# Sharing the low-digit one-hots of the edge count between VectorE and ScalarE, and reordering the attention pipeline's steps on ScalarE, VectorE and TensorE

A Trainium2 kernel in raw Bass, reviewed for correctness before it was run.

## The reference

~~~python
import numpy as np
import jax
import jax.numpy as jnp
def _softmax(x, axis=-1):
    return jax.nn.softmax(x, axis=axis)
def _gelu(x):
    return jax.nn.gelu(x, approximate=True)
def _silu(x):
    return jax.nn.silu(x)
def _sigmoid(x):
    return jax.nn.sigmoid(x)
def _layernorm(x, axis=-1, eps=1e-05):
    m = jnp.mean(x, axis=axis, keepdims=True)
    v = jnp.var(x, axis=axis, keepdims=True)
    return (x - m) / jnp.sqrt(v + eps)
def _scatter_add(tgt, idx, src, axis=0):
    return tgt.at[idx].add(src)
def _segment_sum(src, seg, n):
    return jax.ops.segment_sum(src, seg, n)
kernel_name = 'mk_gnn_ffn_d1_gnn_r32_6e684d'
def setup_inputs(seed: int=0):
    np.random.seed(seed)
    _w = jnp.asarray
    def _rec_inputs():
        import jax
        import jax.numpy as jnp
        _gk = jax.random.key(seed)
        x = -0.0003713 + 1 * jax.random.normal(jax.random.fold_in(_gk, 1), (3125, 256), jnp.float32)
        src = jax.random.randint(jax.random.fold_in(_gk, 2), (50000,), 0, 3125, jnp.int32)
        dst = jax.random.randint(jax.random.fold_in(_gk, 3), (50000,), 0, 3125, jnp.int32)
        _o = jnp.argsort(dst, stable=True)
        src = src[_o]
        dst = dst[_o]
        edge_attr_18 = 0.00023367 + 0.999922 * jax.random.normal(jax.random.fold_in(_gk, 11), (50000, 18), jnp.float32)
        return (x, src, dst, edge_attr_18)
    x, src, dst, edge_attr_18 = _rec_inputs()
    def _L0_gnn_setup():
        import jax, jax.numpy as jnp
        import numpy as np
        N, E = (50000, 25000)
        DIM, H, D = (256, 16, 8)
        DH = D * H
        IN_RPE = 18
        SCALE = D ** (-0.5)
        EPS = 1e-16
        def _segment_softmax(compat, s, num_nodes):
            m = jax.ops.segment_max(compat, s, num_segments=num_nodes)
            ex = jnp.exp(compat - m[s])
            den = jax.ops.segment_sum(ex, s, num_segments=num_nodes)
            return ex / (den[s] + EPS)
        key = jax.random.key(seed)
        ks = jax.random.split(key, 10)
        x = jax.random.normal(ks[0], (N, DIM), dtype=jnp.float32)
        edge_index = jax.random.randint(ks[1], (2, E), 0, N, dtype=jnp.int64)
        edge_attr = jax.random.normal(ks[2], (E, IN_RPE), dtype=jnp.float32)
        Wqkv = jax.random.normal(ks[3], (DIM, 2 * DH + DIM), dtype=jnp.float32) * DIM ** (-0.5)
        bqkv = jnp.zeros((2 * DH + DIM,), dtype=jnp.float32)
        Wk_rpe = jax.random.normal(ks[4], (IN_RPE, DH), dtype=jnp.float32) * IN_RPE ** (-0.5)
        bk_rpe = jnp.zeros((DH,), dtype=jnp.float32)
        Wq_rpe = jax.random.normal(ks[5], (IN_RPE, DH), dtype=jnp.float32) * IN_RPE ** (-0.5)
        bq_rpe = jnp.zeros((DH,), dtype=jnp.float32)
        return {'x': x, 'edge_index': edge_index, 'edge_attr': edge_attr, 'Wqkv': Wqkv, 'bqkv': bqkv, 'Wk_rpe': Wk_rpe, 'bk_rpe': bk_rpe, 'Wq_rpe': Wq_rpe, 'bq_rpe': bq_rpe}
    _L0_gnn_all = _L0_gnn_setup()
    _L0_gnn_in = {k: v for k, v in _L0_gnn_all.items() if k in ('Wqkv', 'bqkv', 'Wk_rpe', 'bk_rpe', 'Wq_rpe', 'bq_rpe')}
    del _L0_gnn_all
    def _L0_ffn_setup():
        import jax, jax.numpy as jnp
        import numpy as np
        B, S, D = (8, 128, 256)
        H = 4 * D
        CAPACITY = 0.5
        key = jax.random.key(seed)
        ks = jax.random.split(key, 6)
        x = jax.random.normal(ks[0], (B, S, D), dtype=jnp.float32)
        attention_mask = jnp.zeros((B, 1, 1, S), dtype=jnp.float32)
        wr = jax.random.normal(ks[1], (D, 1), dtype=jnp.float32) * 0.02
        br = jnp.zeros((1,), dtype=jnp.float32)
        w1 = jax.random.normal(ks[2], (D, H), dtype=jnp.float32) * 0.02
        b1 = jnp.zeros((H,), dtype=jnp.float32)
        w2 = jax.random.normal(ks[3], (H, D), dtype=jnp.float32) * 0.02
        b2 = jnp.zeros((D,), dtype=jnp.float32)
        return {'x': x, 'attention_mask': attention_mask, 'wr': wr, 'br': br, 'w1': w1, 'b1': b1, 'w2': w2, 'b2': b2}
    _L0_ffn_all = _L0_ffn_setup()
    _L0_ffn_in = {k: v for k, v in _L0_ffn_all.items() if k in ('attention_mask', 'wr', 'br', 'w1', 'b1', 'w2', 'b2')}
    del _L0_ffn_all
    return {'x': x, 'src': src, 'dst': dst, 'edge_attr_18': edge_attr_18, 'L0_gnn_Wqkv': _L0_gnn_in['Wqkv'], 'L0_gnn_bqkv': _L0_gnn_in['bqkv'], 'L0_gnn_Wk_rpe': _L0_gnn_in['Wk_rpe'], 'L0_gnn_bk_rpe': _L0_gnn_in['bk_rpe'], 'L0_gnn_Wq_rpe': _L0_gnn_in['Wq_rpe'], 'L0_gnn_bq_rpe': _L0_gnn_in['bq_rpe'], 'L0_ffn_attention_mask': _L0_ffn_in['attention_mask'], 'L0_ffn_wr': _L0_ffn_in['wr'], 'L0_ffn_br': _L0_ffn_in['br'], 'L0_ffn_w1': _L0_ffn_in['w1'], 'L0_ffn_b1': _L0_ffn_in['b1'], 'L0_ffn_w2': _L0_ffn_in['w2'], 'L0_ffn_b2': _L0_ffn_in['b2']}
def reference(x, src, dst, edge_attr_18, L0_gnn_Wqkv, L0_gnn_bqkv, L0_gnn_Wk_rpe, L0_gnn_bk_rpe, L0_gnn_Wq_rpe, L0_gnn_bq_rpe, L0_ffn_attention_mask, L0_ffn_wr, L0_ffn_br, L0_ffn_w1, L0_ffn_b1, L0_ffn_w2, L0_ffn_b2):
    import jax
    import jax.numpy as jnp
    def _L0_gnn_ref(x, edge_index, edge_attr, Wqkv, bqkv, Wk_rpe, bk_rpe, Wq_rpe, bq_rpe):
        import jax, jax.numpy as jnp
        import numpy as np
        N, E = (50000, 25000)
        DIM, H, D = (256, 16, 8)
        DH = D * H
        IN_RPE = 18
        SCALE = D ** (-0.5)
        EPS = 1e-16
        def _segment_softmax(compat, s, num_nodes):
            m = jax.ops.segment_max(compat, s, num_segments=num_nodes)
            ex = jnp.exp(compat - m[s])
            den = jax.ops.segment_sum(ex, s, num_segments=num_nodes)
            return ex / (den[s] + EPS)
        n = x.shape[0]
        e = edge_index.shape[1]
        qkv = x @ Wqkv + bqkv
        q = qkv[:, :DH].reshape(n, H, D)
        k = qkv[:, DH:2 * DH].reshape(n, H, D)
        v = qkv[:, 2 * DH:].reshape(n, H, DIM // H)
        s, t = (edge_index[0], edge_index[1])
        qe = q[s] * SCALE
        ke = k[t]
        ke = ke + (edge_attr @ Wk_rpe + bk_rpe).reshape(e, H, D)
        qe = qe + (edge_attr @ Wq_rpe + bq_rpe).reshape(e, H, D)
        compat = jnp.einsum('ehd,ehd->eh', qe, ke)
        attn = _segment_softmax(compat, s, n)
        msg = (v[t] * attn[..., None]).reshape(e, DIM)
        out = jax.ops.segment_sum(msg, s, num_segments=n)
        return out
    def _L0_ffn_ref(x, attention_mask, wr, br, w1, b1, w2, b2):
        import jax, jax.numpy as jnp
        import numpy as np
        B, S, D = (8, 128, 256)
        H = 4 * D
        CAPACITY = 0.5
        b, s, d = x.shape
        weights = (jnp.einsum('bsd,do->bso', x, wr) + br)[..., 0]
        k = max(1, int(CAPACITY * s))
        kk = k - 1 if k > 1 else 1
        _, idx = jax.lax.top_k(weights, k)
        sel_idx = idx[:, :kk]
        sel = jnp.take_along_axis(x, sel_idx[:, :, None], axis=1)
        h = jax.nn.gelu(jnp.einsum('bkd,dh->bkh', sel, w1) + b1)
        y = jnp.einsum('bkh,hd->bkd', h, w2) + b2
        w_sel = jnp.take_along_axis(weights, sel_idx, axis=1)
        y = y * w_sel[..., None]
        batch_idx = jnp.arange(b)[:, None]
        processed = jnp.zeros_like(x).at[batch_idx, sel_idx].set(y)
        return processed + x
    edge_index = jnp.stack([src, dst])
    x = x + _L0_gnn_ref(_layernorm(x, axis=-1), edge_index, edge_attr_18, L0_gnn_Wqkv, L0_gnn_bqkv, L0_gnn_Wk_rpe, L0_gnn_bk_rpe, L0_gnn_Wq_rpe, L0_gnn_bq_rpe)
    x = x + _L0_ffn_ref(_layernorm(x, axis=-1)[None], L0_ffn_attention_mask, L0_ffn_wr, L0_ffn_br, L0_ffn_w1, L0_ffn_b1, L0_ffn_w2, L0_ffn_b2)[0]
    return x
_drawn_inputs = setup_inputs
def setup_inputs(seed=0):
    import zlib
    import numpy as np
    out = dict(_drawn_inputs(seed))
    spreads = {'L0_gnn_bqkv': (0.0, 0.1),
     'L0_gnn_bk_rpe': (0.0, 0.1),
     'L0_gnn_bq_rpe': (0.0, 0.1),
     'L0_ffn_b1': (0.0, 0.8),
     'L0_ffn_b2': (0.0, 0.8)}
    factors = {'L0_ffn_wr': 4.344, 'L0_ffn_w1': 5.089, 'L0_ffn_w2': 4.731}
    for name, (base, spread) in spreads.items():
        noise = np.random.default_rng([zlib.crc32(name.encode()), seed]).standard_normal(out[name].shape)
        drawn = base * np.exp(spread * noise) if base else spread * noise
        out[name] = jnp.asarray(drawn.astype(out[name].dtype))
    for name, factor in factors.items():
        out[name] = (out[name] * factor).astype(out[name].dtype)
    return out
~~~

## The kernel before

This version passed the check below.

Parts that the change does not touch are left out, as marked.

~~~python
from contextlib import ExitStack
import concourse.bass as bass
from concourse import mybir
F32 = mybir.dt.float32
BF16 = mybir.dt.bfloat16
I32 = mybir.dt.int32
ALU = mybir.AluOpType
ACT = mybir.ActivationFunctionType
AX = mybir.AxisListType
PE_ENGINE = mybir.EngineType.PE
DVE_ENGINE = mybir.EngineType.DVE
NODES, DIM, EDGES, ATTRS = 3125, 256, 50000, 18
HEADS, QK = 16, 128
HEAD_QK = QK // HEADS
HEAD_V = DIM // HEADS
QKV = 2 * QK + DIM
KV = QK + DIM
HIDDEN = 1024
KEPT = NODES // 2 - 1
SCALE = HEAD_QK**-0.5
EPS_LN, EPS_DEN = 1e-5, 1e-16
BIG = 1e30
BN = 125
NB = NODES // BN
EP, EC = 125, EDGES // 125
HALF = 8
STEPS = EC // (2 * HALF)
TILE = 128
SC = 16
NSC = -(-(EDGES // TILE + NB) // SC)
NT = NSC * SC
PARTS = 8
PT = SC // PARTS
BATCH = 4
NBATCH = SC // BATCH
ONE, SRC, LOW, DST, WIDE = ATTRS, ATTRS + 1, ATTRS + 2, ATTRS + 3, ATTRS + 4
VD = HEAD_V + 1
ACCW = HEADS * VD
GCOL = NT // 4
assert NB * BN == NODES and STEPS * 2 * HALF == EC and STEPS == NB and NT == 4 * GCOL
assert PARTS * HEADS == 128
def gnn_ffn_kernel(nc, x, src, dst, attrs, Wqkv, bqkv, Wk, bk, Wq, bq, mask, wr, br, w1, b1, w2, b2, out):
    records = nc.dram_tensor("edge_records", [NT * TILE, WIDE], F32, kind="Internal").ap()
    kv_rows = nc.dram_tensor("kv_rows", [NODES, KV], F32, kind="Internal").ap()
    route_dram = nc.dram_tensor("route_dram", [NODES], F32, kind="Internal").ap()
    with ExitStack() as keep:
        def lasting(name, shape, dt=F32):
            return keep.enter_context(nc.sbuf_tensor(name, shape, dt))
# ... lines 49 to 62 left out
def order_edges(nc, c, x, src, dst, attrs, Wqkv, bqkv, records, kv_rows):
    with ExitStack() as ctx:
        def sb(name, shape, dt=F32):
            return ctx.enter_context(nc.sbuf_tensor(name, shape, dt))
        def sem(name):
            return ctx.enter_context(nc.semaphore(name))
# ... lines 69 to 91 left out
        wqkv_sb = sb("wqkv_sb", [128, 2, QKV])
        ps = [ctx.enter_context(nc.psum_tensor(f"ps_a{i}", [128, 512], F32)) for i in range(8)]
        with ExitStack() as first:
            def sb1(name, shape, dt=F32):
                return first.enter_context(nc.sbuf_tensor(name, shape, dt))
            def sem1(name):
                return first.enter_context(nc.semaphore(name))
            low_hot = sb1("low_hot", [EP, 2, HALF, BN], BF16)
            high_hot = sb1("high_hot", [EP, 2, HALF, NB], BF16)
            edges_in = sem1("edges_in")
            nodes_in = sem1("nodes_in")
            prefilled = sem1("prefilled")
            made = sem1("made")
            digits = sem1("digits")
            hot_ready = sem1("hot_ready")
            counts_ready = sem1("counts_ready")
            table_filled = sem1("table_filled")
            summed = sem1("summed")
            totals_ready = sem1("totals_ready")
            layout_step = sem1("layout_step")
            buckets_ready = sem1("buckets_ready")
            block = first.enter_context(nc.Block())
            @block.sync
            def _(sp):
                sp.dma_start(src_i[:], src.rearrange("(p c) -> p c", c=EC)).then_inc(edges_in, 16)
# ... lines 117 to 119 left out
                sp.dma_start(wqkv_sb[:], Wqkv.rearrange("(k p) n -> p k n", p=128)).then_inc(nodes_in, 16)
                sp.dma_start(bqkv_sb[:], bqkv.rearrange("(a n) -> a n", a=1).broadcast_to([BN, QKV])).then_inc(nodes_in, 16)
                sp.wait_ge(made, 10)
                records_v = records.rearrange("(p a r) w -> a p (r w)", p=128, a=16)
                for a in range(16):
# ... lines 125 to 128 left out
            def _(pool):
                nc.gpsimd.iota(iota_i[:], pattern=[[1, 128]], base=0, channel_multiplier=0).then_inc(made, 1)
                nc.gpsimd.iota(tile_no_i[:], pattern=[[GCOL, 4]], base=0, channel_multiplier=1).then_inc(made, 1)
                nc.gpsimd.memset(c["ident"][:], 0.0).then_inc(made, 1)
                nc.gpsimd.memset(c["ones"][:], 1.0).then_inc(made, 1)
                pool.wait_ge(made, 4)
                nc.gpsimd.affine_select(out=c["ident"][:], in_=c["ident"][:], compare_op=ALU.not_equal, fill=1.0,
                                        base=0, pattern=[[-1, 128]], channel_multiplier=1).then_inc(made, 1)
                nc.gpsimd.affine_select(out=c["below"][:], in_=c["ones"][:], compare_op=ALU.is_gt, fill=0.0,
                                        base=0, pattern=[[-1, 128]], channel_multiplier=1).then_inc(made, 1)
                nc.gpsimd.affine_select(out=c["above"][:], in_=c["ones"][:], compare_op=ALU.is_gt, fill=0.0,
                                        base=0, pattern=[[1, 128]], channel_multiplier=-1).then_inc(made, 1)
                nc.gpsimd.memset(empty[:], 0.0).then_inc(made, 1)
                pool.wait_ge(made, 8)
                nc.gpsimd.memset(empty[:, :, SRC], -1.0).then_inc(made, 1)
                nc.gpsimd.memset(empty[:, :, LOW], -1.0).then_inc(made, 1)
            @block.vector
            def _(dve):
                dve.wait_ge(made, 2)
                nc.vector.tensor_copy(c["iota"][:], iota_i[:]).then_inc(digits, 1)
                nc.vector.tensor_copy(iota_b[:], iota_i[:]).then_inc(digits, 1)
                nc.vector.tensor_copy(tile_no[:], tile_no_i[:]).then_inc(digits, 1)
                nc.vector.memset(table[:, :, 0:1], 0.0).then_inc(digits, 1)
                dve.wait_ge(edges_in, 16)
                nc.vector.tensor_copy(src_f[:], src_i[:]).then_inc(digits, 1)
                dve.wait_ge(digits, 5)
                nc.vector.tensor_scalar(high_i[:], src_f[:], 1.0 / BN, None, ALU.mult).then_inc(digits, 1)
                dve.wait_ge(digits, 6)
                nc.vector.tensor_copy(high_f[:], high_i[:]).then_inc(digits, 1)
                dve.wait_ge(digits, 7)
                nc.vector.scalar_tensor_tensor(low_f[:], high_f[:], -float(BN), src_f[:], ALU.mult, ALU.add).then_inc(digits, 1)
                dve.wait_ge(digits, 8)
                nc.vector.tensor_scalar(fix[:], low_f[:], 0.0, None, ALU.is_lt).then_inc(digits, 1)
                dve.wait_ge(digits, 9)
                nc.vector.tensor_tensor(high_f[:], high_f[:], fix[:], ALU.subtract).then_inc(digits, 1)
                nc.vector.scalar_tensor_tensor(low_f[:], fix[:], float(BN), low_f[:], ALU.mult, ALU.add).then_inc(digits, 1)
                dve.wait_ge(digits, 11)
                nc.vector.tensor_scalar(fix[:], low_f[:], float(BN), None, ALU.is_ge).then_inc(digits, 1)
                dve.wait_ge(digits, 12)
                nc.vector.tensor_tensor(high_f[:], high_f[:], fix[:], ALU.add).then_inc(digits, 1)
                nc.vector.scalar_tensor_tensor(low_f[:], fix[:], -float(BN), low_f[:], ALU.mult, ALU.add).then_inc(digits, 1)
                dve.wait_ge(digits, 14)
                with dve.Fori(0, STEPS) as i:
                    for u in range(2):
                        col = bass.ds(i * (2 * HALF) + u * HALF, HALF)
                        dve.wait_ge(counts_ready, i * 2 + (u + 1))
                        nc.vector.tensor_tensor(low_hot[:, u], iota_b[0:EP, None, 0:BN].broadcast_to([EP, HALF, BN]),
                                                low_f[:, col].unsqueeze(2).broadcast_to([EP, HALF, BN]), ALU.is_equal)
                        nc.vector.tensor_tensor(high_hot[:, u], iota_b[0:EP, None, 0:NB].broadcast_to([EP, HALF, NB]),
                                                high_f[:, col].unsqueeze(2).broadcast_to([EP, HALF, NB]), ALU.is_equal).then_inc(hot_ready, 1)
                dve.wait_ge(table_filled, 2 + 2 * STEPS)
                for b in range(NB):
                    nc.vector.tensor_tensor_scan(table[:, b, 1:], table[:, b, 1:], table[:, b, 1:], 0.0, ALU.add, ALU.max).then_inc(summed, 1)
                dve.wait_ge(totals_ready, 2)
                nc.vector.tensor_scalar(total_i[:], ps[0][0:BN, 0:NB], float(TILE - 1), None, ALU.add).then_inc(layout_step, 1)
                dve.wait_ge(layout_step, 1)
                nc.vector.tensor_scalar(tiles_i[:], total_i[:], 7, None, ALU.logical_shift_right).then_inc(layout_step, 1)
                dve.wait_ge(layout_step, 2)
                nc.vector.tensor_copy(tiles_f[:], tiles_i[:]).then_inc(layout_step, 1)
# ... lines 188 to 191 left out
                nc.vector.tensor_tensor(passed[:], tile_end[0:GCOL, None, :].broadcast_to([GCOL, 4, NB]),
                                        tile_no[:].unsqueeze(2).broadcast_to([GCOL, 4, NB]), ALU.is_le).then_inc(layout_step, 1)
                dve.wait_ge(layout_step, 6)
                nc.vector.scalar_tensor_tensor(base[:], tile_start[:], float(TILE), ps[1][0:BN, 0:NB], ALU.mult, ALU.add).then_inc(layout_step, 1)
                nc.vector.tensor_reduce(bucket_col[:], passed[:], AX.X, ALU.add).then_inc(layout_step, 1)
                dve.wait_ge(layout_step, 8)
                nc.vector.tensor_scalar(bucket_col[:], bucket_col[:], float(NB - 1), None, ALU.min).then_inc(layout_step, 1)
                dve.wait_ge(buckets_ready, 1)
                nc.vector.tensor_copy(c["bucket_of_tile"][:], ps[2][0:1, 0:NT])
            @block.tensor
            def _(pe):
                pe.sem_inc(counts_ready, 2)
                with pe.Fori(0, STEPS) as i:
                    for u in range(2):
                        pe.wait_ge(hot_ready, i * 2 + (u + 1))
                        pe.wait_ge(table_filled, i * 2 + (u + 1))
                        for k in range(HALF):
                            last = nc.tensor.matmul(ps[u][0:BN, k * NB:(k + 1) * NB], low_hot[:, u, k], high_hot[:, u, k], start=True, stop=True)
                        last.then_inc(counts_ready, 1)
                pe.wait_ge(summed, NB)
                pe.wait_ge(made, 7)
                pe.wait_ge(table_filled, 2 + 2 * STEPS)
                nc.tensor.matmul(ps[0][0:BN, 0:NB], c["ones"][0:BN, 0:BN], table[:, :, EC], start=True, stop=True).then_inc(totals_ready, 1)
                nc.tensor.matmul(ps[1][0:BN, 0:NB], c["above"][0:BN, 0:BN], table[:, :, EC], start=True, stop=True).then_inc(totals_ready, 1)
                pe.wait_ge(layout_step, 9)
                for k in range(4):
                    last = nc.tensor.matmul(ps[2][0:1, k * GCOL:(k + 1) * GCOL], bucket_col[:, k:k + 1], c["ident"][0:GCOL, 0:GCOL], start=True, stop=True)
                last.then_inc(buckets_ready, 1)
            @block.scalar
            def _(act):
                act.sem_inc(table_filled, 2)
                with act.Fori(0, STEPS) as i:
                    for u in range(2):
                        act.wait_ge(counts_ready, i * 2 + (u + 3))
                        nc.scalar.activation(table[:, :, bass.ds(i * (2 * HALF) + (u * HALF + 1), HALF)],
                                             ps[u][0:BN, 0:HALF * NB].rearrange("p (k b) -> p b k", b=NB), ACT.Copy).then_inc(table_filled, 1)
        place_edges(nc, c, ps, src_f, low_f, high_f, dst_i, attr_sb, table, base, wqkv_sb, bqkv_sb, records, kv_rows)
def place_edges(nc, c, ps, src_f, low_f, high_f, dst_i, attr_sb, table, base, wqkv_sb, bqkv_sb, records, kv_rows):
    with ExitStack() as ctx:
        def sb(name, shape, dt=F32):
            return ctx.enter_context(nc.sbuf_tensor(name, shape, dt))
        def sem(name):
            return ctx.enter_context(nc.semaphore(name))
        low_hot = sb("low_hot_f", [EP, 2, HALF, BN])
        low_rows = sb("low_rows", [BN, 2, HALF, EP])
# ... lines 237 to 281 left out
        def _(sp):
            with sp.Fori(0, STEPS) as i:
                sp.wait_ge(scattered[0], (i + 1) * (16 * HALF))
                sp.sem_inc(records_free, 1)
                sp.wait_ge(kv_ready, i + 1)
                sp.dma_start(kv_rows[bass.ds(i * BN, BN), :], kv_out[:]).then_inc(kv_stored, 16)
                sp.wait_ge(scattered[1], (i + 1) * (16 * HALF))
                sp.sem_inc(records_free, 1)
# ... lines 290 to 292 left out
        def _(pool):
            nc.gpsimd.memset(record[:, :, :, ONE], 1.0).then_inc(ones_set, 1)
            with pool.Fori(0, STEPS) as i:
                for u in range(2):
# ... lines 297 to 299 left out
                    for k in range(HALF):
                        nc.gpsimd.indirect_dma_start(
                            out=records, out_offset=bass.IndirectOffsetOnAxis(ap=slot[:, u, k:k + 1], axis=0),
                            in_=record[:, u, k, :], in_offset=None).then_inc(scattered[u], 16)
            for u in range(2):
                pool.wait_ge(scattered[u], 16 * HALF * STEPS)
        def halves(eng, half):
            half(0, 0, True)
# ... lines 308 to 316 left out
        def _(act):
# ... lines 318 to 325 left out
            def half(i, u, more):
# ... lines 327 to 330 left out
                act.activation(record[:, u, :, LOW], low_f[:, columns(n)], ACT.Copy)
                act.activation(record[:, u, :, DST].bitcast(I32), dst_i[:, columns(n)], ACT.Copy).then_inc(records_built, 1)
                if u == 1:
                    act.wait_ge(node_transposed, i + 1)
                    act.activation(normed_t[:].rearrange("p a b -> p (a b)"), X0[:, 0:2 * BN], ACT.Copy).then_inc(normed_rows, 1)
                if more:
                    copy_low_rows(n + 1, 1 - u)
# ... lines 338 to 343 left out
        def _(dve):
            dve.sem_inc(ranks_ready, 1)
            dve.sem_inc(picked_ready, 1)
            nc.vector.tensor_scalar(bq_scaled[:], bqkv_sb[:, 0:QK], SCALE, None, ALU.mult).then_inc(bias_ready, 1)
            dve.wait_ge(bias_ready, 1)
            def add_bias(i):
# ... lines 350 to 447 left out
def attend(nc, c, records, kv_rows, Wk, bk, Wq, bq):
    with ExitStack() as ctx:
        def sb(name, shape, dt=F32):
            return ctx.enter_context(nc.sbuf_tensor(name, shape, dt))
        def ps(name):
            return ctx.enter_context(nc.psum_tensor(name, [128, 512], F32))
        def sem(name):
            return ctx.enter_context(nc.semaphore(name))
        iota, ident, ones, acc = c["iota"], c["ident"], c["ones"], c["acc"]
        gt = c["bucket_of_tile"]
        K = ATTRS + 1
# ... lines 459 to 462 left out
        ATTR_PARTS, WEIGHT_PARTS = (0, 0, 0, 1, 1, 2), (0, 1, 2, 0, 1, 0)
        PAIRS = len(ATTR_PARTS)
        KS = PAIRS * K
# ... lines 466 to 478 left out
        W = PT * 128
# ... lines 480 to 542 left out
        MAX_STEPS = 19
        block = ctx.enter_context(nc.Block())
        ADD_LAG, SUM_LAG, WEIGH_LAG = 7, 6, 5
        TOTAL = NSC * NBATCH
        def batch(n, p, b, d):
            return n * NBATCH + (b + d), n + (b + d) // NBATCH, (p + (b + d) // NBATCH) % 2, (b + d) % NBATCH
        def exists(number, total=TOTAL):
            return not isinstance(number, int) or 0 <= number < total
        def all_steps(eng, step):
# ... lines 552 to 568 left out
        def _(sp):
            records_v = records.rearrange("(n t p) w -> n p t w", t=SC, p=128)
            with sp.Fori(0, NSC // 2) as it:
                for u in range(2):
# ... lines 573 to 576 left out
                    sp.sem_inc(records_free, 1)
                    sp.dma_start(rec[:, u], records_v[bass.ds(n, 1)].rearrange("a p t w -> p (a t) w")).then_inc(records_in[u], 16)
        @block.gpsimd
        def _(pool):
# ... lines 581 to 605 left out
        def _(act):
# ... lines 607 to 615 left out
            act.sem_inc(den_ready, 1)
            nc.scalar.activation(ident_b[:], ident[:], ACT.Copy).then_inc(ident_ready, 1)
            def attr_part(g, pg, part):
                first, count = ATTR_PARTS.index(part), ATTR_PARTS.count(part)
                if part == 0:
                    act.wait_ge(records_in[pg], (g - pg) * 8 + 16)
                    source = rec[:, pg, :, 0:K]
                else:
                    act.wait_ge(rest_ready, g * 2 + part)
                    source = arest[:, part - 1]
                nc.scalar.activation(parts[:, pg, :, first:first + count, :], source.unsqueeze(2).broadcast_to([128, SC, count, K]), ACT.Copy).then_inc(part_ready, 1)
            for part in range(3):
                attr_part(0, 0, part)
            act.wait_ge(wpart_step, 5)
            for j, part in enumerate(WEIGHT_PARTS):
                act.dma_start(wstack[j * K:(j + 1) * K], wparts[:, part]).then_inc(weights_spread, 16)
            def step(n, p, b):
                m = n - 1
                if b == 1 and exists(n + 1, NSC):
                    attr_part(n + 1, 1 - p, 1)
                if b == 0 and exists(m, NSC):
                    act.wait_ge(rows_transposed, m + 3)
                    act.wait_ge(shifted_ready, m + 1)
                    nc.scalar.activation(cs[:], P_max[:], ACT.Copy).then_inc(rows_ready, 1)
                B, g, pg, bb = batch(n, p, b, 2)
                if exists(B):
                    act.wait_ge(attr_transposed, B + 1)
                    act.wait_ge(q_ready, B + 1)
                    nc.scalar.activation(attr_rows[:, bb % 2], P_parts[:], ACT.Copy).then_inc(attr_rows_ready, 1)
                B, g, pg, bb = batch(n, p, b, 1)
                if exists(B):
                    act.wait_ge(k_ready, B + 1)
                    if not isinstance(B, int) or B > 0:
                        act.wait_ge(product_ready, B)
                    nc.scalar.activation(keys[:, bb % 2], P_k[:], ACT.Copy).then_inc(keys_ready, 1)
                    act.wait_ge(node_transposed, B + 1)
                    act.wait_ge(q_ready, B + 1)
                    if bb == 0:
                        act.wait_ge(rescaled, g + 1)
                        nc.scalar.activation(first_node[:, pg:pg + 1], P_rows[0:BN, 0:1], ACT.Copy)
                    nc.scalar.activation(node_rows[:, bb % 2], P_rows[0:BN, :], ACT.Copy).then_inc(node_rows_ready, 1)
                if b == 0 and exists(m, NSC):
                    act.wait_ge(ends_transposed, m + 1)
                    r = P_max[0:1, :].rearrange("a (e j k h) -> a e j h k", e=2, j=2, h=HEADS)
                    act.activation(edges[:, 0, :, :, 0:PARTS], r[:, 0], ACT.Copy)
                    act.activation(edges[:, 1, :, :, 1:PARTS + 1], r[:, 1], ACT.Copy).then_inc(ends_ready, 1)
                if b == 1 and exists(m, NSC):
                    act.wait_ge(shifted_ready, m + 2)
                    act.wait_ge(weights_transposed, m + 1)
                    act.wait_ge(rescaled, m + 2)
                    nc.scalar.activation(weight_rows[:], shifted[:], ACT.Exp).then_inc(exp_ready, 1)
                    act.wait_ge(weights_transposed, m + 2)
                    act.wait_ge(weighted_ready, m * NBATCH + 2 * NBATCH)
                    act.wait_ge(den_ready, m * NBATCH + 1)
                    nc.scalar.activation(weights[:].rearrange("p (k i) h -> p k i h", i=PT),
                                         P_max[:, 0:W].rearrange("p (i k h) -> p k i h", i=PT, k=PARTS), ACT.Copy).then_inc(weights_ready, 1)
                if b == 3 and exists(n, NSC):
                    act.wait_ge(records_in[p], (n - p) * 8 + 16)
                    act.wait_ge(rows_transposed, n + 2)
                    nc.scalar.activation(src_wide[:].rearrange("p i k h -> p k i h"),
                                         rec[:, p, :, SRC:SRC + 1].rearrange("p (k i) a -> p k i a", i=PT).broadcast_to([128, PARTS, PT, HEADS]),
                                         ACT.Copy).then_inc(src_wide_ready, 1)
                if b == 0 and exists(n + 1, NSC):
                    attr_part(n + 1, 1 - p, 0)
                if b == 1 and exists(n + 1, NSC):
                    attr_part(n + 1, 1 - p, 2)
                B, g, pg, bb = batch(n, p, b, -WEIGH_LAG)
                if exists(B):
                    act.wait_ge(weights_ready, g + 1)
                    act.wait_ge(sums_ready, B * BATCH + (2 * SC - BATCH))
                    nc.scalar.activation(weighted[:, bb % 2, :, :, HEAD_V], weights[:, bb * BATCH:(bb + 1) * BATCH, :], ACT.Copy).then_inc(den_ready, 1)
                B, g, pg, bb = batch(n, p, b, 2)
                if exists(B):
                    act.wait_ge(records_in[pg], (g - pg) * 8 + 16)
                    act.wait_ge(sums_ready, B * BATCH + BATCH)
                    for t in range(BATCH):
                        last = nc.scalar.activation(distance[:, t], iota[:, 0:BN], ACT.Abs, scale=-1.0, bias=rec[:, pg, bb * BATCH + t, LOW:LOW + 1])
                    last.then_inc(distance_ready, 1)
                    act.wait_ge(distance_ready, B + 1)
                    nc.scalar.activation(onehot[:, pg, bb * BATCH:(bb + 1) * BATCH], distance[:], ACT.Relu, scale=-1.0, bias=ones[:, 0:1]).then_inc(onehot_ready, 1)
            all_steps(act, step)
        @block.vector
        def _(dve):
# ... lines 699 to 716 left out
            def counted(ins):
                ins.then_inc(max_step, 1)
            def after(m, k):
                dve.wait_ge(max_step, m * MAX_STEPS + k)
            def mark_changes(m):
                dve.wait_ge(rows_ready, m + 1)
# ... lines 723 to 753 left out
            def full_maxima(m):
                dve.wait_ge(carry_transposed, m + 1)
                counted(nc.vector.tensor_copy(carry[:], P_max[:, W:W + 2]))
                after(m, 16)
# ... lines 758 to 767 left out
            def rescale_carried(m, p):
                dve.wait_ge(factor_spread, m + 1)
                nc.vector.tensor_scalar(rescale[:], P_max[0:BN, 0:HEADS], first_node[:, p:p + 1], 1.0, ALU.mult, ALU.add).then_inc(rescaled, 1)
                g = buckets(DVE_ENGINE, m * SC, 1)[0]
                a = acc[:, bass.ds(g, 1), :].rearrange("p a (h d) -> p (a h) d", d=VD)
                dve.wait_ge(rescaled, m + 3)
                dve.wait_ge(added, m * SC + BATCH)
                nc.vector.tensor_tensor(a, a, rescale[:].unsqueeze(2).broadcast_to([BN, HEADS, VD]), ALU.mult).then_inc(acc_rescaled, 1)
            def step(n, p, b):
                m = n - 1
# ... lines 778 to 780 left out
                maxima = exists(m, NSC)
                def add_sums(k):
                    if exists(Z):
                        a = acc[:, bass.ds(regs[k], 1), :].rearrange("p a d -> p (a d)")
                        dve.wait_ge(added, Z * BATCH + (k + BATCH))
                        dve.wait_ge(sums_ready, Z * BATCH + (2 * SC + k + 1))
                        nc.vector.tensor_tensor(a, a, P_z[k][0:BN, 0:ACCW], ALU.add).then_inc(added, 1)
                if exists(Z):
                    regs = buckets(DVE_ENGINE, Z * BATCH, BATCH)
                    dve.wait_ge(acc_rescaled, gz + 1)
                add_sums(0)
                if b == 1 and maxima:
                    add_sums(1)
                    full_maxima(m)
                if exists(B):
                    dve.wait_ge(keys_ready, B + 2)
                    dve.wait_ge(q_ready, B + 3)
                    dve.wait_ge(score_ready, B + (NBATCH + 1))
                    nc.vector.tensor_tensor(product[:], keys[:, bb % 2], P_q[:], ALU.mult).then_inc(product_ready, 1)
                if not (b == 1 and maxima):
                    add_sums(1)
                if b == 0 and maxima:
                    mark_changes(m)
                add_sums(2)
                if b == 0 and maxima:
                    scale_changes(m)
                    scan_forward(m)
                if exists(B):
                    dve.wait_ge(product_ready, B + 2)
                    dve.wait_ge(rows_transposed, n + 1)
                    k0 = bb * BATCH // PT
                    nc.vector.tensor_reduce(score[:, pg, :, k0:k0 + BATCH // PT, :].rearrange("p i k h -> p k i h"),
                                            product[:].rearrange("p (k i h d) -> p k i h d", i=PT, h=HEADS, d=HEAD_QK), AX.X, ALU.add).then_inc(score_ready, 1)
                add_sums(3)
                if b == 0 and maxima:
                    scan_backward(m)
                if exists(V):
                    tiles = slice(bv * BATCH, (bv + 1) * BATCH)
                    dve.wait_ge(weights_ready, gv + 1)
                    dve.wait_ge(sums_ready, V * BATCH + (2 * SC - BATCH))
                    nc.vector.tensor_tensor(weighted[:, bv % 2, :, :, 0:HEAD_V],
                                            kv[:, pv, tiles, QK:KV].rearrange("p t (h d) -> p t h d", d=HEAD_V),
                                            weights[:, tiles, :].unsqueeze(3).broadcast_to([128, BATCH, HEADS, HEAD_V]), ALU.mult).then_inc(weighted_ready, 1)
                if b == 0 and maxima:
                    gaps(m)
# ... lines 826 to 833 left out
        def _(pe):
# ... lines 835 to 839 left out
            def step(n, p, b):
                m = n - 1
                Z, gz, pz, bz = batch(n, p, b, -SUM_LAG)
                def sums(tiles):
                    if exists(Z):
                        pe.wait_ge(weighted_ready, Z + (2 * NBATCH + 1))
# ... lines 846 to 859 left out
                if b == 2 and exists(m, NSC):
                    pe.wait_ge(max_step, m * MAX_STEPS + MAX_STEPS)
                    pe.wait_ge(weights_ready, m + 1)
                    nc.tensor.matmul(P_max[0:BN, 0:HEADS], ones[0:HEADS, 0:BN], factor[:], start=True, stop=True).then_inc(factor_spread, 1)
                B, g, pg, bb = batch(n, p, b, 1)
                A, ga, pa, ba = batch(n, p, b, 2)
                if exists(A):
                    pe.wait_ge(part_ready, ga * 3 + 3)
                    pe.wait_ge(node_rows_ready, A + 1)
                    pe.wait_ge(attr_rows_ready, A + 1)
                    for k in range(BATCH):
                        last = nc.tensor.transpose(P_parts[:, k * 128:(k + 1) * 128], parts[:, pa, ba * BATCH + k].rearrange("p j a -> p (j a)"), ident_b[:])
                    last.then_inc(attr_transposed, 1)
                if exists(B):
                    pe.wait_ge(attr_rows_ready, B + 2)
                    if isinstance(B, int) and B == 0:
                        pe.wait_ge(weights_spread, 16 * PAIRS)
                    pe.wait_ge(keys_ready, B + 1)
                    pe.wait_ge(kv_in[pg * NBATCH + bb], (g - pg) * 32 + 64)
                    for k in range(BATCH):
                        cols = slice(k * 128, (k + 1) * 128)
                        nc.tensor.matmul(P_k[:, cols], attr_rows[:, bb % 2, cols], wstack[:, 1, :], start=True, stop=False)
                        last = nc.tensor.matmul(P_k[:, cols], ident[:], kv[:, pg, bb * BATCH + k, 0:QK], start=False, stop=True)
                    last.then_inc(k_ready, 1)
                if exists(B):
                    pe.wait_ge(onehot_ready, B + 1)
                    pe.wait_ge(attr_rows_ready, A + 2 if exists(A) else A + 1)
                    for k in range(BATCH):
                        last = nc.tensor.transpose(P_rows[0:BN, k * 128:(k + 1) * 128], onehot[:, pg, bb * BATCH + k], ident[:])
                    last.then_inc(node_transposed, 1)
                if b == 1 and exists(m, NSC):
                    pe.wait_ge(max_step, m * MAX_STEPS + 13)
                    pe.sem_inc(carry_seen, 1)
                    for j in range(2):
                        last = nc.tensor.transpose(P_max[:, W + j:W + j + 1], carry_rows[:, j].rearrange("a k h -> a (k h)"), ident[0:1, 0:1])
                    last.then_inc(carry_transposed, 1)
                    sums(range(0, 2))
                    pe.wait_ge(exp_ready, m + 2)
                    for i in range(PT):
                        last = nc.tensor.transpose(P_max[:, i * 128:(i + 1) * 128], weight_rows[:, i * 128:(i + 1) * 128], ident[:])
                    last.then_inc(weights_transposed, 1)
                sums(range(2 if b == 1 and exists(m, NSC) else 0, BATCH))
                if b == 0 and exists(m, NSC):
                    pe.wait_ge(max_step, m * MAX_STEPS + 4)
                    for j, col in enumerate((run[:, 1, 0:1], cs[:, W:W + 1], run[:, 1, W - 1:W], cs[:, 2 * W - 1:2 * W])):
                        last = nc.tensor.transpose(P_max[0:1, j * 128:(j + 1) * 128], col, ident[:])
                    last.then_inc(ends_transposed, 1)
                if exists(B):
                    regs = buckets(PE_ENGINE, B * BATCH, BATCH)
                    pe.wait_ge(node_rows_ready, B + 3)
                    pe.wait_ge(product_ready, B + 1)
# ... lines 911 to 917 left out
def feed_forward(nc, c, wr, br, w1, b1, w2, b2, route_dram, out):
    GB = 5
    GN = GB * BN
    NG = NB // GB
    FC = HIDDEN // 128
    SPLIT = [(0, 320), (320, GN - 320)]
    with ExitStack() as ctx:
        def sb(name, shape, dt=F32):
            return ctx.enter_context(nc.sbuf_tensor(name, shape, dt))
        def ps(name):
            return ctx.enter_context(nc.psum_tensor(name, [128, 512], F32))
        def sem(name):
            return ctx.enter_context(nc.semaphore(name))
# ... lines 931 to 987 left out
        def _(sp):
            sp.dma_start(wr_sb[:], wr.rearrange("d a -> a d").broadcast_to([BN, DIM])).then_inc(loaded, 16)
            sp.dma_start(br_sb[:], br.rearrange("(a n) -> a n", a=1).broadcast_to([BN, 1])).then_inc(loaded, 16)
            sp.dma_start(w1_sb[:], w1.rearrange("(k p) n -> p k n", p=128)).then_inc(loaded, 16)
            with nc.allow_non_contiguous_dma(reason="1024 biases, once"):
# ... lines 993 to 997 left out
            sp.wait_ge(route_out, 16)
            sp.dma_start(route_row[:], route_dram.rearrange("(a n) -> a n", a=1).broadcast_to([BN, NODES])).then_inc(route_in, 16)
            out_v = out.rearrange("(b p) d -> p b d", p=BN)
            for g in range(NG):
# ... lines 1002 to 1006 left out
        def _(act):
# ... lines 1008 to 1010 left out
            def copy_stage(g):
                act.wait_ge(transposed, g * 2 + 1)
                nc.scalar.activation(stage[:], normed[:, bass.ds(g * GB, GB), :], ACT.Copy).then_inc(staged, 1)
            def copy_transposed(g, k):
                act.wait_ge(transposed, g * 2 + (k + 2))
                nc.scalar.activation(normed_t[:, k, bass.ds(g * GN, 4 * BN)], P_t[0][:, 0:4 * BN], ACT.Copy)
                nc.scalar.activation(normed_t[:, k, bass.ds(g * GN + 4 * BN, BN)], P_t[1][:, 0:BN], ACT.Copy).then_inc(normed_t_ready, 1)
            def up(g):
                act.wait_ge(down_ready, g * GB + 1)
                for f in range(FC):
                    for j, (at, n) in enumerate(SPLIT):
                        act.wait_ge(up_ready, g * (2 * FC) + (2 * f + j + 1))
                        nc.scalar.activation(hidden[:, f, at:at + n], P_h[f % 2][j][:, 0:n], ACT.Gelu_apprx_tanh,
                                             bias=b1_sb[:, f:f + 1]).then_inc(hidden_ready, 1)
            def down(g, more):
                for b in range(GB):
                    act.wait_ge(down_ready, g * GB + (b + 2))
                    nc.scalar.activation(y[:, bass.ds(g * GB + b, 1), 0:DIM].rearrange("p a d -> p (a d)"), P_y[b % 2][0:BN, 0:DIM], ACT.Copy).then_inc(y_ready, 1)
                    if more and b in (1, 3):
                        copy_transposed(g + 1, b // 2)
# ... lines 1031 to 1176 left out
_INS = ["x", "src", "dst", "edge_attr_18", "L0_gnn_Wqkv", "L0_gnn_bqkv", "L0_gnn_Wk_rpe", "L0_gnn_bk_rpe", "L0_gnn_Wq_rpe", "L0_gnn_bq_rpe",
        "L0_ffn_attention_mask", "L0_ffn_wr", "L0_ffn_br", "L0_ffn_w1", "L0_ffn_b1", "L0_ffn_w2", "L0_ffn_b2"]
_OUTS = [((NODES, DIM), "float32")]
def kernel(**inputs):
# ... lines 1181 to 1186 left out
    for name in _INS:
        a = _np.ascontiguousarray(inputs[name])
        arrays[f"in_{name}_dram"] = a
        args.append(nc.dram_tensor(f"in_{name}_dram", a.shape, _mybir.dt.from_np(a.dtype), kind="ExternalInput").ap())
    for i, (shape, dtype) in enumerate(_OUTS):
        dt = _mybir.dt.from_np(_np.dtype(dtype))
        args.append(nc.dram_tensor(f"out_{i}_dram", shape, dt, kind="ExternalOutput").ap())
# ... lines 1194 to 1197 left out
~~~

## The change

The counting phase gives three of every eight low-digit one-hots to ScalarE, which builds them as relu(1 - |low - iota|), so that VectorE compares only five columns per half step. ScalarE builds the next half's one-hots before it copies the current half's counts into `table`. In the attention phase the first part of the bf16 attribute split moves from batch 0 to batch 1, the carry transposes move ahead of the key matmuls, accumulator additions 2 and 3 are taken earlier and in batch 1 `full_maxima` comes before addition 1, so that the softmax chain is reached sooner and TensorE waits less.

~~~diff
--- before.py
+++ after.py
@@ -23,8 +23,10 @@
 BN = 125
 NB = NODES // BN
 EP, EC = 125, EDGES // 125
 HALF = 8
+BY_ACT = 3
+BY_DVE = HALF - BY_ACT
 STEPS = EC // (2 * HALF)
 TILE = 128
 SC = 16
 NSC = -(-(EDGES // TILE + NB) // SC)
@@ -97,14 +99,17 @@
             def sem1(name):
                 return first.enter_context(nc.semaphore(name))
             low_hot = sb1("low_hot", [EP, 2, HALF, BN], BF16)
             high_hot = sb1("high_hot", [EP, 2, HALF, NB], BF16)
+            distance = sb1("distance_a", [EP, BY_ACT, BN])
             edges_in = sem1("edges_in")
             nodes_in = sem1("nodes_in")
             prefilled = sem1("prefilled")
             made = sem1("made")
             digits = sem1("digits")
             hot_ready = sem1("hot_ready")
+            distance_ready = sem1("distance_ready_a")
+            last_hot_ready = sem1("last_hot_ready")
             counts_ready = sem1("counts_ready")
             table_filled = sem1("table_filled")
             summed = sem1("summed")
             totals_ready = sem1("totals_ready")
@@ -171,10 +176,10 @@
                 with dve.Fori(0, STEPS) as i:
                     for u in range(2):
                         col = bass.ds(i * (2 * HALF) + u * HALF, HALF)
                         dve.wait_ge(counts_ready, i * 2 + (u + 1))
-                        nc.vector.tensor_tensor(low_hot[:, u], iota_b[0:EP, None, 0:BN].broadcast_to([EP, HALF, BN]),
-                                                low_f[:, col].unsqueeze(2).broadcast_to([EP, HALF, BN]), ALU.is_equal)
+                        nc.vector.tensor_tensor(low_hot[:, u, 0:BY_DVE], iota_b[0:EP, None, 0:BN].broadcast_to([EP, BY_DVE, BN]),
+                                                low_f[:, bass.ds(i * (2 * HALF) + u * HALF, BY_DVE)].unsqueeze(2).broadcast_to([EP, BY_DVE, BN]), ALU.is_equal)
                         nc.vector.tensor_tensor(high_hot[:, u], iota_b[0:EP, None, 0:NB].broadcast_to([EP, HALF, NB]),
                                                 high_f[:, col].unsqueeze(2).broadcast_to([EP, HALF, NB]), ALU.is_equal).then_inc(hot_ready, 1)
                 dve.wait_ge(table_filled, 2 + 2 * STEPS)
                 for b in range(NB):
@@ -203,8 +208,9 @@
                 pe.sem_inc(counts_ready, 2)
                 with pe.Fori(0, STEPS) as i:
                     for u in range(2):
                         pe.wait_ge(hot_ready, i * 2 + (u + 1))
+                        pe.wait_ge(last_hot_ready, i * 2 + (u + 1))
                         pe.wait_ge(table_filled, i * 2 + (u + 1))
                         for k in range(HALF):
                             last = nc.tensor.matmul(ps[u][0:BN, k * NB:(k + 1) * NB], low_hot[:, u, k], high_hot[:, u, k], start=True, stop=True)
                         last.then_inc(counts_ready, 1)
@@ -219,13 +225,29 @@
                 last.then_inc(buckets_ready, 1)
             @block.scalar
             def _(act):
                 act.sem_inc(table_filled, 2)
-                with act.Fori(0, STEPS) as i:
+                act.wait_ge(digits, 14)
+                act.wait_ge(made, 4)
+                def last_one_hot(n, u):
+                    act.wait_ge(counts_ready, n + 1)
+                    for k in range(BY_ACT):
+                        last = nc.scalar.activation(distance[:, k], c["iota"][0:EP, 0:BN], ACT.Abs, scale=-1.0, bias=low_f[:, bass.ds(n * HALF + (BY_DVE + k), 1)])
+                    last.then_inc(distance_ready, 1)
+                    act.wait_ge(distance_ready, n + 1)
+                    nc.scalar.activation(low_hot[:, u, BY_DVE:HALF], distance[:], ACT.Relu, scale=-1.0, bias=c["ones"][0:EP, 0:1]).then_inc(last_hot_ready, 1)
+                def fill_table(n, u):
+                    act.wait_ge(counts_ready, n + 3)
+                    nc.scalar.activation(table[:, :, bass.ds(n * HALF + 1, HALF)],
+                                         ps[u][0:BN, 0:HALF * NB].rearrange("p (k b) -> p b k", b=NB), ACT.Copy).then_inc(table_filled, 1)
+                last_one_hot(0, 0)
+                with act.Fori(0, STEPS - 1) as i:
                     for u in range(2):
-                        act.wait_ge(counts_ready, i * 2 + (u + 3))
-                        nc.scalar.activation(table[:, :, bass.ds(i * (2 * HALF) + (u * HALF + 1), HALF)],
-                                             ps[u][0:BN, 0:HALF * NB].rearrange("p (k b) -> p b k", b=NB), ACT.Copy).then_inc(table_filled, 1)
+                        last_one_hot(i * 2 + (u + 1), 1 - u)
+                        fill_table(i * 2 + u, u)
+                last_one_hot(2 * STEPS - 1, 1)
+                fill_table(2 * STEPS - 2, 0)
+                fill_table(2 * STEPS - 1, 1)
         place_edges(nc, c, ps, src_f, low_f, high_f, dst_i, attr_sb, table, base, wqkv_sb, bqkv_sb, records, kv_rows)
 def place_edges(nc, c, ps, src_f, low_f, high_f, dst_i, attr_sb, table, base, wqkv_sb, bqkv_sb, records, kv_rows):
     with ExitStack() as ctx:
         def sb(name, shape, dt=F32):
@@ -631,9 +653,9 @@
                 act.dma_start(wstack[j * K:(j + 1) * K], wparts[:, part]).then_inc(weights_spread, 16)
             def step(n, p, b):
                 m = n - 1
                 if b == 1 and exists(n + 1, NSC):
-                    attr_part(n + 1, 1 - p, 1)
+                    attr_part(n + 1, 1 - p, 0)
                 if b == 0 and exists(m, NSC):
                     act.wait_ge(rows_transposed, m + 3)
                     act.wait_ge(shifted_ready, m + 1)
                     nc.scalar.activation(cs[:], P_max[:], ACT.Copy).then_inc(rows_ready, 1)
@@ -658,8 +680,10 @@
                     act.wait_ge(ends_transposed, m + 1)
                     r = P_max[0:1, :].rearrange("a (e j k h) -> a e j h k", e=2, j=2, h=HEADS)
                     act.activation(edges[:, 0, :, :, 0:PARTS], r[:, 0], ACT.Copy)
                     act.activation(edges[:, 1, :, :, 1:PARTS + 1], r[:, 1], ACT.Copy).then_inc(ends_ready, 1)
+                if b == 1 and exists(n + 1, NSC):
+                    attr_part(n + 1, 1 - p, 1)
                 if b == 1 and exists(m, NSC):
                     act.wait_ge(shifted_ready, m + 2)
                     act.wait_ge(weights_transposed, m + 1)
                     act.wait_ge(rescaled, m + 2)
@@ -674,10 +698,8 @@
                     act.wait_ge(rows_transposed, n + 2)
                     nc.scalar.activation(src_wide[:].rearrange("p i k h -> p k i h"),
                                          rec[:, p, :, SRC:SRC + 1].rearrange("p (k i) a -> p k i a", i=PT).broadcast_to([128, PARTS, PT, HEADS]),
                                          ACT.Copy).then_inc(src_wide_ready, 1)
-                if b == 0 and exists(n + 1, NSC):
-                    attr_part(n + 1, 1 - p, 0)
                 if b == 1 and exists(n + 1, NSC):
                     attr_part(n + 1, 1 - p, 2)
                 B, g, pg, bb = batch(n, p, b, -WEIGH_LAG)
                 if exists(B):
@@ -789,30 +811,29 @@
                     regs = buckets(DVE_ENGINE, Z * BATCH, BATCH)
                     dve.wait_ge(acc_rescaled, gz + 1)
                 add_sums(0)
                 if b == 1 and maxima:
-                    add_sums(1)
                     full_maxima(m)
+                add_sums(1)
                 if exists(B):
                     dve.wait_ge(keys_ready, B + 2)
                     dve.wait_ge(q_ready, B + 3)
                     dve.wait_ge(score_ready, B + (NBATCH + 1))
                     nc.vector.tensor_tensor(product[:], keys[:, bb % 2], P_q[:], ALU.mult).then_inc(product_ready, 1)
-                if not (b == 1 and maxima):
-                    add_sums(1)
+                add_sums(2)
                 if b == 0 and maxima:
                     mark_changes(m)
-                add_sums(2)
+                add_sums(3)
                 if b == 0 and maxima:
                     scale_changes(m)
+                if b == 0 and maxima:
                     scan_forward(m)
                 if exists(B):
                     dve.wait_ge(product_ready, B + 2)
                     dve.wait_ge(rows_transposed, n + 1)
                     k0 = bb * BATCH // PT
                     nc.vector.tensor_reduce(score[:, pg, :, k0:k0 + BATCH // PT, :].rearrange("p i k h -> p k i h"),
                                             product[:].rearrange("p (k i h d) -> p k i h d", i=PT, h=HEADS, d=HEAD_QK), AX.X, ALU.add).then_inc(score_ready, 1)
-                add_sums(3)
                 if b == 0 and maxima:
                     scan_backward(m)
                 if exists(V):
                     tiles = slice(bv * BATCH, (bv + 1) * BATCH)
@@ -869,8 +890,14 @@
                     pe.wait_ge(attr_rows_ready, A + 1)
                     for k in range(BATCH):
                         last = nc.tensor.transpose(P_parts[:, k * 128:(k + 1) * 128], parts[:, pa, ba * BATCH + k].rearrange("p j a -> p (j a)"), ident_b[:])
                     last.then_inc(attr_transposed, 1)
+                if b == 1 and exists(m, NSC):
+                    pe.wait_ge(max_step, m * MAX_STEPS + 13)
+                    pe.sem_inc(carry_seen, 1)
+                    for j in range(2):
+                        last = nc.tensor.transpose(P_max[:, W + j:W + j + 1], carry_rows[:, j].rearrange("a k h -> a (k h)"), ident[0:1, 0:1])
+                    last.then_inc(carry_transposed, 1)
                 if exists(B):
                     pe.wait_ge(attr_rows_ready, B + 2)
                     if isinstance(B, int) and B == 0:
                         pe.wait_ge(weights_spread, 16 * PAIRS)
@@ -886,20 +913,16 @@
                     pe.wait_ge(attr_rows_ready, A + 2 if exists(A) else A + 1)
                     for k in range(BATCH):
                         last = nc.tensor.transpose(P_rows[0:BN, k * 128:(k + 1) * 128], onehot[:, pg, bb * BATCH + k], ident[:])
                     last.then_inc(node_transposed, 1)
+                early = 1 if b == 1 and exists(m, NSC) else 0
+                sums(range(early))
                 if b == 1 and exists(m, NSC):
-                    pe.wait_ge(max_step, m * MAX_STEPS + 13)
-                    pe.sem_inc(carry_seen, 1)
-                    for j in range(2):
-                        last = nc.tensor.transpose(P_max[:, W + j:W + j + 1], carry_rows[:, j].rearrange("a k h -> a (k h)"), ident[0:1, 0:1])
-                    last.then_inc(carry_transposed, 1)
-                    sums(range(0, 2))
                     pe.wait_ge(exp_ready, m + 2)
                     for i in range(PT):
                         last = nc.tensor.transpose(P_max[:, i * 128:(i + 1) * 128], weight_rows[:, i * 128:(i + 1) * 128], ident[:])
                     last.then_inc(weights_transposed, 1)
-                sums(range(2 if b == 1 and exists(m, NSC) else 0, BATCH))
+                sums(range(early, BATCH))
                 if b == 0 and exists(m, NSC):
                     pe.wait_ge(max_step, m * MAX_STEPS + 4)
                     for j, col in enumerate((run[:, 1, 0:1], cs[:, W:W + 1], run[:, 1, W - 1:W], cs[:, 2 * W - 1:2 * W])):
                         last = nc.tensor.transpose(P_max[0:1, j * 128:(j + 1) * 128], col, ident[:])
~~~

## The check

The check is the build for the chip, then a run in the instruction-level simulator with its race detector on. The run must end, and the outputs must be finite and agree with the reference within bounds. The ways it can end:

A. it passes
B. a data race: two accesses to the same memory (SBUF, PSUM or DRAM) that nothing orders, a PSUM bank conflict among them
C. a semaphore race: a wait that different increments can meet, or an increment or clear that is not ordered with a wait and can change what the wait sees
D. deadlock or hang: instructions wait on each other for ever, whether the build finds the cycle, the simulator stops, or the run times out
E. NaN or inf turns up in an output or on the way
F. wrong values: finite, but they differ from the reference by more than the check allows
G. a read of memory that was never written or still holds another tile's data, or an access out of bounds
H. the build refuses the kernel: no space, an operand or instruction that the hardware rules do not allow, or a check of the builder such as low-precision accumulation
I. the chip stops the program with an error

## The review, before the run

**`distance` in `order_edges` (highest risk).** One buffer `[EP, BY_ACT, BN]` serves all 50 half steps. ScalarE writes it with three Abs activations and reads it with one Relu.
- Write before read is covered by `act.wait_ge(distance_ready, n + 1)`.
- The opposite direction, Relu(n-1) reading before Abs(n) overwrites, has only `act.wait_ge(counts_ready, n + 1)`.
- `counts_ready` starts at 2, so n + 1 proves matmul groups up to n-2, and hence Relu(n-2) through `last_hot_ready`. Relu(n-1) is not proved.
- At n = 1 the wait is for 2, which `pe.sem_inc(counts_ready, 2)` alone meets. Abs(1) therefore follows Relu(0) with nothing between them.
- In the steady loop `fill_table(n-2)` stands between, but it waits for the same n + 1.
- ScalarE never waits on `last_hot_ready`.

Only program order on one engine separates the two accesses. The older code does not rely on that. `product` is rewritten after `dve.wait_ge(score_ready, ...)`. `weights` is rewritten after `act.wait_ge(den_ready, m * NBATCH + 1)`, counting ScalarE's own reads. Even a second memset of `empty` waits for `made` 8. In `attend`, the same Abs/Relu pair is protected because the next step first waits on `node_transposed`, which needs `onehot_ready`. That protection was not carried over. A second buffer alternating with n, or a wait on the previous `last_hot_ready`, would close it.

**`low_hot`.** VectorE writes columns 0:5 and ScalarE 5:8, which are disjoint. TensorE waits for both `hot_ready` and `last_hot_ready`. Reuse two halves later is covered by `counts_ready` n + 1 on both writers. Safe.

**Counts and trips.** The prologue builds one-hot 0. The 24 trips build 1..48 and fill 0..47. The tail builds 49 and fills 48 and 49. `table_filled` ends at 2 + 50, which matches VectorE's wait. Slot parity is right: n = 2i+1 goes to slot 1 and 2i+2 to slot 0. The last bias column is 49*8+7 = 399 of 400. The last table column is 400 of 401.

**Deadlock in the count.** One-hot n needs matmul n-2. Matmul n needs one-hot n and fill n-2. Fill n follows one-hot n+1 on ScalarE. There is no cycle.

**Inputs.** `digits` 14 covers the final `low_f` and `iota`; `made` 4 covers `ones`. Safe.

**Numerics.** Integers below 125 give exactly 0 or 1 in bf16.

**Build.** The bias `low_f[:, bass.ds(...)]` has a loop-dependent address. The shown bias operands elsewhere are static, so a small risk of refusal remains. The extra SBUF is 1500 bytes per partition.

**Attention, batch 1.**
- VectorE's `add_sums(1)` in batch 1 waits for a sum 1 that TensorE issued one step earlier (`ADD_LAG` 7, `SUM_LAG` 6), so not for one behind this step's `exp_ready`. Exp needs `full_maxima`, already issued, and the first remainder `rest_ready`.
- ScalarE's keys need only the previous step's product, so delaying this step's product closes no cycle.
- The engine that makes the remainders is not shown. A cycle would need it to wait for part 1 before gathering a batch that TensorE needs in this same step.
- The three parts still finish in batch 1, before TensorE's `part_ready` wait in batch 2.

**`P_max`.** The earlier carry transposes still wait for `max_step` 13, after the edge values have been read out. The exp transposes follow `exp_ready`, after VectorE's carry copy. Safe as far as shown.

**`sums(range(0))`.** This only repeats waits, assuming the hidden body increments per tile, as the `sums_ready` arithmetic implies.

**Accumulator additions.** They stay in order 0..3 with the same `added` values.

Least trusted: reuse of `distance` between consecutive `last_one_hot` calls. The doubt is whether the race detector accepts program order on one engine for a write after a read; the waits in the older code suggest that it does not.

A 0.27, B 0.57, C 0.02, D 0.05, E 0.01, F 0.02, G 0.01, H 0.04, I 0.01

Forecast: B

## The result

The version failed with a data race.

~~~text
RaceCondition: Single-core race (core 0)
WRITE(distance_a) without proper synchronization with prior op READ(distance_a) which is Activation instruction #4, but this WRITE is only synchronized with Activation instructions through #3.
Prior Instruction I-256 : ACT Activation wait:S[distance_ready_a]>=1 out=[dt.bfloat16@low_hot_set+625:[[2000, 125], [1, 375]]] in=[dt.float32@distance_a_set:[[375, 125], [1, 375]], dt.float32@ones_set:[[128, 125], [1, 1]], -1, 0] func=ActivationFunctionType.Relu  update:S[last_hot_ready]++1
Current Instruction I-277 : ACT Activation out=[dt.float32@distance_a_set:[[375, 125], [1, 125]]] in=[dt.float32@iota_row_set:[[128, 125], [1, 125]], dt.float32@low_f_set:R[Activation_tmp_275][[400, 125], [1, 1]], -1, 0] func=ActivationFunctionType.Abs 
  F
~~~

## The repair

A later version passed the same check. Against the failing version:

~~~diff
--- before.py
+++ after.py
@@ -224,18 +224,20 @@
                     last = nc.tensor.matmul(ps[2][0:1, k * GCOL:(k + 1) * GCOL], bucket_col[:, k:k + 1], c["ident"][0:GCOL, 0:GCOL], start=True, stop=True)
                 last.then_inc(buckets_ready, 1)
             @block.scalar
             def _(act):
                 act.sem_inc(table_filled, 2)
                 act.wait_ge(digits, 14)
                 act.wait_ge(made, 4)
                 def last_one_hot(n, u):
                     act.wait_ge(counts_ready, n + 1)
+                    if not isinstance(n, int) or n > 0:
+                        act.wait_ge(last_hot_ready, n)
                     for k in range(BY_ACT):
                         last = nc.scalar.activation(distance[:, k], c["iota"][0:EP, 0:BN], ACT.Abs, scale=-1.0, bias=low_f[:, bass.ds(n * HALF + (BY_DVE + k), 1)])
                     last.then_inc(distance_ready, 1)
                     act.wait_ge(distance_ready, n + 1)
                     nc.scalar.activation(low_hot[:, u, BY_DVE:HALF], distance[:], ACT.Relu, scale=-1.0, bias=c["ones"][0:EP, 0:1]).then_inc(last_hot_ready, 1)
                 def fill_table(n, u):
                     act.wait_ge(counts_ready, n + 3)
                     nc.scalar.activation(table[:, :, bass.ds(n * HALF + 1, HALF)],
                                          ps[u][0:BN, 0:HALF * NB].rearrange("p (k b) -> p b k", b=NB), ACT.Copy).then_inc(table_filled, 1)
~~~

## Why

**The fault.** `distance` in `order_edges` is one buffer for all 50 half steps. Each `last_one_hot(n, u)` writes it with three Abs activations and then reads it with one Relu. Two waits surround these accesses:

- `act.wait_ge(distance_ready, n + 1)` orders the Relu after the Abs writes of the same call.
- `act.wait_ge(counts_ready, n + 1)` is the only wait at the head of the next call, and it says nothing about the previous Relu.

`counts_ready` starts at 2 through `pe.sem_inc(counts_ready, 2)`, and each matmul group adds one. A value of n + 1 therefore proves groups 0 to n-2. Group n-2 waited for `last_hot_ready` n-1, which proves Relu(n-2). Relu(n-1), the last reader of `distance`, stays unproved. From n = 2 on `fill_table(n-2)` runs just before, but its wait is also for n + 1.

**How the message arises.** The call `last_one_hot(0, 0)` issues Abs for k = 0, 1, 2 and then the Relu. These match Activation instructions #1 to #4 if only activations are numbered.

The prior instruction confirms the call: it waits for `distance_ready_a` at 1, which is n = 0, and it writes `low_hot_set+625`. That offset is 5 × 125, the first ScalarE column of slot 0.

ScalarE's own wait on `distance_ready` gave it proof of the third Abs, "through #3". Nothing it waited on afterwards covers #4.

The current instruction writes 125 elements from the start of `distance_a_set`, so k = 0. Its bias address is in a register, so it lies in the loop. It must be the call with n = 1. At n = 2 the wait for `counts_ready` 3 would prove matmul group 0 and through it the Relu of n = 0. At n = 1 the wait is for 2, which the initial increment alone satisfies.

**The repair.** Two lines do all the work:

- `act.wait_ge(last_hot_ready, n)` makes the writes of call n wait until n Relus have completed, that is, through Relu(n-1).
- The guard `if not isinstance(n, int) or n > 0` only leaves out the empty wait in the prologue. Calls 1 to 48 in the loop and call 49 in the tail all carry it.

This is a real order between the read and the overwrite, not a silencing of the check. It adds no cycle, because the awaited Relu is earlier in the same ScalarE program and waits only for its own Abs.

The `counts_ready` wait stays. It protects the `low_hot` slot, which TensorE reads, not `distance`.

**What has nothing to do with it.** The repaired version passes with the VectorE/ScalarE split of `low_hot`, the trip counts, the loop-addressed bias and all the reordering in `attend` unchanged. None of these is a fault under this check.

**What is not settled.** The message shows only the pair n = 0 and n = 1. By the same arithmetic every later pair lacks the order too, but no run shows those. A second `distance` buffer alternating with n would also fit the existing proof of Relu(n-2); not run.

## On a chip

Nothing shown settles this. The Trainium skill's PSUM page says ScalarE's queue is strict FIFO, and the ScalarE activation page says back-to-back ACTIVATEs overlap by about 93 ns. The first Abs overwrites the elements the Relu reads first, so real damage looks unlikely, but that is an inference and not run.

## The review in hindsight

The review was right, and it named the exact buffer and pair of accesses. The deciding step was to turn the wait into a proof: "`counts_ready` starts at 2, so n + 1 proves matmul groups up to n-2, and hence Relu(n-2) through `last_hot_ready`. Relu(n-1) is not proved." It then took n = 1, where the wait is met by the initial increment alone, and that is the pair in the message.

The remaining question was whether program order on one engine would satisfy the detector. The review answered it from the older code, which waits even for ScalarE's own reads, for example `act.wait_ge(den_ready, m * NBATCH + 1)`. It also compared the twin Abs/Relu pair in `attend`, where `node_transposed` supplies the missing order.

One of the two cures it offered, a wait on the previous `last_hot_ready`, is the repair. Its small doubt about the loop-addressed bias was closed by the run, which got past the build and reported that operand as a register address.

## What to carry to other kernels

When a scratch buffer is written and read by the same engine on every trip, look for a wait before the overwrite that proves the previous read complete; here the check did not accept ScalarE's program order alone. Subtract the semaphore's initial credit before deciding which trip a wait proves: a credit of two, sized for a two-slot buffer, proves one trip too few for a single-slot one. When a pattern is copied from another phase, find the wait that protected its buffer there and check that it came along.
